# A change to a kernel

A Trainium2 kernel in raw Bass. Each change is traced through the code before it is run; then its result is given, and at the end why.

## The inputs

From the reference program:

~~~python
kernel_name = 'mk_audio_tower_d1_tok_audfeat2048_r4_778e33'
~~~

The reference program's inputs, by name, type and shape:

~~~text
x: float32 [64, 125, 64]
L0_tok_W: float32 [1024, 512]
L0_tok_b: float32 [512]
L0_tok_g1: float32 [1024]
L0_tok_b1: float32 [1024]
L0_tok_g2: float32 [512]
L0_tok_b2: float32 [512]
L0_attn_w_gate: float32 [2816, 512]
L0_attn_g_gate: float32 [512]
L0_attn_w_down: float32 [512, 1408]
L0_attn_g_down: float32 [1408]
L0_ffn_router_w: float32 [32, 512]
L0_ffn_w_gate: float32 [32, 512, 192]
L0_ffn_w_up: float32 [32, 512, 192]
L0_ffn_w_down: float32 [32, 192, 512]
~~~

## The kernel

This version passes the check below. Parts that the changes do not touch are left out, as marked.

~~~python
import concourse.bass as bass
from concourse import mybir
from contextlib import ExitStack
F32 = mybir.dt.float32
F32R = mybir.dt.float32r
BF16 = mybir.dt.bfloat16
F16 = mybir.dt.float16
I32 = mybir.dt.int32
ALU = mybir.AluOpType
ACT = mybir.ActivationFunctionType
AX = mybir.AxisListType
NB, NPATCH, TIN, FEAT = 64, 7, 16, 64
TOK = NB * NPATCH
NG, G = 4, TOK // 4
KIN = TIN * FEAT
KC = KIN // 128
D = 512
DC = D // 128
I1 = 1408
IC = I1 // 128
NE, TOPK, IE = 32, 8, 192
P = 128
LIST = 32
NL = 96
ROW = D + NE
ROWS = P + TOK
IH = IE // 2
WG = 2 * 4 * IE
WCOLS = WG + 2 * D
MAGIC = 1.5 * 2.0 ** 23
QUANT_MAGIC = MAGIC + 0x3E00
R = 12
NLIST = 8
EPS6, EPS5 = 1e-6, 1e-5
N_ROOTS = 6 * NG
def wait(eng, sem, value):
    if isinstance(value, int) and value <= 0:
        return
    eng.wait_ge(sem, value)
class Tile:
    def __init__(self, t):
        self.t, self.slot, self.two, self.four = t, t % R, t % 2, t % 4
    def upto(self, d=0):
        return self.t + d + 1
    def loaded(self):
        return 16 * (self.t // R + 1)
    def gathered(self):
        return 16 * (self.t // 4 + 1)
    def added(self):
        return 16 * (self.t // 2 + 1)
class Quad:
    def __init__(self, k, i):
        self.k, self.i, self.two, self.four = k, i, i, i
    def upto(self, d=0):
        return 2 * self.k + (NE + self.i + d + 1)
    def first_list(self):
        return NLIST * self.k + 4 * self.i
    def lists(self, u):
        return R * self.k + (NE + 4 * self.i + u + 1)
    def slot_of(self, u):
        return (NE + 4 * self.i + u) % R
    def loaded(self, u):
        return 16 * self.k + 16 * ((NE + 4 * self.i + u) // R + 1)
    def gathered(self):
        return 16 * self.k + 16 * (NE // 4 + 1)
def pairs_of(eng, pairs_i, table_ready):
    eng.wait_ge(table_ready, 2)
    n_pairs = eng.value_load(pairs_i[0:1, 0:1], min_val=1, max_val=11)
    with eng.Fori(0, n_pairs) as k:
        yield k, n_pairs
def program(nc, x, w_tok, vecs, gb1, w_in, w_down, g_down, w_router, we_gate_up, we_down, out):
    rows_dram = nc.dram_tensor("token_rows", (ROWS, ROW), F32).ap()
    acc_dram = [nc.dram_tensor(f"sum{n}", (ROWS, D), F32).ap() for n in range(2)]
    ctx = ExitStack()
    with ctx:
        def sb(name, shape, dt):
            return ctx.enter_context(nc.sbuf_tensor(name, shape, dt))
        def sem(name):
            return ctx.enter_context(nc.semaphore(name))
# ... lines 80 to 83 left out
        def early(cols):
            at[0] += cols
            assert at[0] <= 12 * D
            return scrap[:, at[0] - cols:at[0]]
# ... lines 88 to 102 left out
        def after(cols):
            spare[0] += cols
            assert spare[0] <= DC * I1
            return w_t32[:, spare[0] - cols:spare[0]]
# ... lines 107 to 131 left out
        part = [h, scrap[0:G, 0:NG * D].rearrange("p (g d) -> p g d", g=NG)]
# ... lines 133 to 153 left out
        before = ranked[0:G, :].bitcast(BF16).rearrange("p (g t) -> p g t", g=NG)
# ... lines 155 to 190 left out
        sought = sb("sought", [128, NL // 4], F32)
        gate_w = sb("gate_w", [128, 2], F32)
        pick = sb("pick", [NE, 2, 128], F16)
        owns = sb("owns", [128, 2, NE], F32)
# ... lines 195 to 200 left out
        ps = ctx.enter_context(nc.psum_tensor("ps", [128, 8, 512], F32))
        def bank(b, n=1):
            return ps[:, b:b + n, :].rearrange("p b c -> p (b c)")
        def q2t_parts(g):
            b = 6 if g < 3 else 0
            return ((0, 9), bank(b)), ((9, IC), bank(b + 1))
        def q1t_part(g):
            return ps[:, (4, 4, 7, 6)[g], 0:DC * G // 2]
        def z_bank(g):
            return bank(7 if g < 3 else 2)[0:G, :]
        def low_half(t):
            return t.bitcast(F16)[:, 0::2]
        def patch_bank(g, c):
            b = (0, 6)[g % 2]
            return ps[:, b + c // 4, (c % 4) * G:(c % 4 + 1) * G]
        def gate_up_of(n):
            return slots[n][:, 0:WG].rearrange("p (n c i) -> p n c i", n=2, c=4)
        def down_of(n):
            return slots[n][0:IH, WG:WCOLS].rearrange("p (c d) -> p c d", c=2)
# ... lines 220 to 228 left out
        ld_got = [sem(f"ld_got{n}") for n in range(4)]
        added = [sem(f"added{n}") for n in range(2)]
        ld_part = [sem(f"ld_part{n}") for n in range(3)]
        dve_chain = sem("dve_chain")
        pool_chain = sem("pool_chain")
# ... lines 234 to 274 left out
        logit_read = sem("logit_read")
        max_ready = sem("max_ready")
        exp_ready = sem("exp_ready")
        gate_ready = sem("gate_ready")
        rows_out = sem("rows_out")
        sums_ready = sem("sums_ready")
        gather_go = sem("gather_go")
        scatter_go = sem("scatter_go")
        mask_ready = sem("mask_ready")
        rank_done = sem("rank_done")
        flip_ready = sem("flip_ready")
        count_ready = sem("count_ready")
        place_ready = sem("place_ready")
        over_ready = sem("over_ready")
        start_done = sem("start_done")
        owner_ready = sem("owner_ready")
        tables_done = sem("tables_done")
        table_ready = sem("table_ready")
        table_read = sem("table_read")
        pick_ready = sem("pick_ready")
        owns_ready = sem("owns_ready")
        weight_ready = sem("weight_ready")
        where_ready = sem("where_ready")
        spread_done = sem("spread_done")
        total_ready = sem("total_ready")
        place_done = sem("place_done")
        hit_ready = sem("hit_ready")
        idx_ready = sem("idx_ready")
        add_ready = sem("add_ready")
        gu_done = sem("gu_done")
        xt_done = sem("xt_done")
        xt_ready = sem("xt_ready")
        silu_ready = sem("silu_ready")
        hid_ready = sem("hid_ready")
        ht_done = sem("ht_done")
        ht_ready = sem("ht_ready")
        y_done = sem("y_done")
        y_ready = sem("y_ready")
        fin_ready = sem("fin_ready")
        out_done = sem("out_done")
        act_out_done = sem("act_out_done")
        block = ctx.enter_context(nc.Block())
        we_down_v = we_down.rearrange("e (p c) d -> e p (c d)", c=2)
        ABS_COLS = (slice(0, 8), slice(8, 8 + DC))
        ABS_PART = [0, 3, 6, 9, 11, 14, 17, 20, 22]
        WIN_PART = [0, 6, 11, 17, 22]
        DOWN_PART = [0, 3, 6, 9, 11]
        win_v = w_in.rearrange("p (b d) -> p b d", b=22)
        wdown_v = w_down.rearrange("p (c d) -> p c d", c=IC)
        out_v = out.rearrange("b n d -> (b n) d")
        def bcast(v, n):
            return v.rearrange("(a n) -> a n", a=1).broadcast_to([G, n])
        def store(eng, g, n_pairs, done):
            eng.wait_ge(fin_ready, 4 * n_pairs + g)
            eng.dma_start(out_v[g * G:(g + 1) * G, :], part[0][:, g, :]).then_inc(done, 16)
        @block.sync
        def _(sp):
            def load_x(g):
                sp.dma_start(xt[:, g, :], x[g * G:(g + 1) * G, :]).then_inc(ld_x[g], 16)
            def load_down_piece(m):
                a, b = DOWN_PART[m], DOWN_PART[m + 1]
                sp.dma_start(w_down_raw[:, a:b, :], wdown_v[:, a:b, :]).then_inc(ld_wdown[m], 16)
# ... lines 337 to 342 left out
            def load_in_piece(n):
                a, b = WIN_PART[n], WIN_PART[n + 1]
                sp.dma_start(w_in_raw[:, a:b, :], win_v[:, a:b, :]).then_inc(ld_win[n], 16)
# ... lines 346 to 361 left out
            def load_gate_up(e, n):
                sp.dma_start(slots[n][:, 0:WG], we_gate_up[e, :, :]).then_inc(ld_gu[n], 16)
            def load_down(e, n):
                sp.dma_start(slots[n][0:IH, WG:WCOLS], we_down_v[e, :, :]).then_inc(ld_dn[n], 16)
            def load_expert(t):
                load_gate_up(t, t)
                load_down(t, t)
# ... lines 369 to 394 left out
            for t in range(R, NE):
                sp.wait_ge(gu_done, t - R + 1)
                load_gate_up(t, t % R)
                sp.wait_ge(y_done, t - R + 1)
                load_down(t, t % R)
            for k, n_pairs in pairs_of(sp, pairs_i, table_ready):
                for n in range(NLIST):
# ... lines 402 to 404 left out
                    load_gate_up(bass.ds(e, 1), s)
                    sp.wait_ge(y_done, R * k + (NE - R + n + 1))
                    load_down(bass.ds(e, 1), s)
            for g in (0, 2):
                store(sp, g, n_pairs, out_done)
            sp.wait_ge(out_done, 16 * 2)
        @block.gpsimd
        def _(pool):
            chain = [0]
            def link(ins):
                chain[0] += 1
                ins.then_inc(pool_chain, 1)
                pool.wait_ge(pool_chain, chain[0])
            link(nc.gpsimd.memset(ones[:, :], 1.0))
            link(nc.gpsimd.memset(ident[:, :], 0.0))
            link(nc.gpsimd.affine_select(out=ident[:, :], in_=ident[:, :], compare_op=ALU.not_equal, fill=1.0,
                                         base=0, pattern=[[-1, 128]], channel_multiplier=1))
            link(nc.gpsimd.tensor_copy(ident16[:, :], ident[:, :]))
            nc.gpsimd.tensor_copy(ident_h[:, :], ident[:, :])
            link(nc.gpsimd.memset(minus_half[:, :], -0.5))
            nc.gpsimd.memset(minus_one[:, :], -1.0)
            nc.gpsimd.memset(magic[:, :], QUANT_MAGIC)
            nc.gpsimd.memset(neg_magic[:, :], -MAGIC)
            nc.gpsimd.memset(unshift[:, :], -1536.0)
            nc.gpsimd.memset(zeros[:, :], 0.0).then_inc(consts, 1)
            roots = [0]
            def root(count=1):
                for _ in range(count):
                    n = roots[0]
                    roots[0] += 1
                    pool.wait_ge(root_ready, n + 1)
                    nc.gpsimd.tensor_tensor(root_out[:, n:n + 1], root_in[:, n:n + 1], minus_half[:, :], ALU.pow
                                            ).then_inc(root_done, 1)
            def affine(g):
                if g == 0:
                    pool.wait_ge(bc_ready, 3)
                pool.wait_ge(norm_ready, g + 1)
                link(nc.gpsimd.tensor_tensor(h[:, g, :], h[:, g, :], g2_bc[:, :], ALU.mult))
                nc.gpsimd.tensor_tensor(h[:, g, :], h[:, g, :], b2_bc[:, :], ALU.add).then_inc(affine_ready, 1)
            def down_gain(g):
                if g == 0:
                    pool.wait_ge(ld_late, 32)
                pool.wait_ge(swi_ready, g + 1)
                if g >= 2:
                    pool.wait_ge(q2t_done, g - 1)
                nc.gpsimd.tensor_tensor(swg[:, g % 2, :], swi[:, g % 2, :], gdn_bc[:, :], ALU.mult).then_inc(swg_ready, 1)
            root()
            link(nc.gpsimd.memset(before[:, :, :], 1.0))
            nc.gpsimd.affine_select(out=before[:, :, :], in_=before[:, :, :], compare_op=ALU.is_gt, fill=-1.0,
                                    base=0, pattern=[[-G, NG], [1, TOK]], channel_multiplier=-1).then_inc(consts, 1)
            link(nc.gpsimd.memset(before_e[:, :], 1.0))
            nc.gpsimd.affine_select(out=before_e[:, :], in_=before_e[:, :], compare_op=ALU.is_gt, fill=0.0,
                                    base=0, pattern=[[1, NE]], channel_multiplier=-1).then_inc(consts, 1)
            nc.gpsimd.memset(ones16[:, :], 1.0).then_inc(consts, 1)
            nc.gpsimd.memset(neg16[:, :], -1.0).then_inc(consts, 1)
            for t, pattern, base, mult in ((iota_e, [[0, 1]], 0, 1), (iota_e16, [[0, 1]], 0, 1), (iota_t, [[1, NL]], 0, 0),
                                           (trow, [[1, TOK]], P, 0), (iota_p, [[0, 1]], 0, 1), (iota_p2, [[0, 1]], 0, 2)):
                nc.gpsimd.iota(t[:, :], pattern=pattern, base=base, channel_multiplier=mult,
                               allow_small_or_imprecise_dtypes=True).then_inc(consts, 1)
            def levels_down(m):
                if m == 0:
                    pool.wait_ge(tot_read, 2)
                w = w_down_raw[:, DOWN_PART[m]:DOWN_PART[m + 1], :]
                nc.gpsimd.tensor_scalar(w, w, wscale[:, 1:2], MAGIC, ALU.mult, ALU.add).then_inc(pool_level_ready, 1)
            root()
            root()
# ... lines 471 to 477 left out
            root()
            affine(2)
            root()
            affine(3)
            root()
            for m in range(4):
                levels_down(m)
            root()
            for g in range(NG):
                down_gain(g)
                root()
            root(NG)
            def gather(m):
                s = m.four
                pool.wait_ge(idx_ready, m.upto())
                if isinstance(m, Quad) and not isinstance(m.k, int):
                    pool.wait_ge(hid_ready, m.upto(-2))
                else:
                    wait(pool, hid_ready, m.upto(-4))
                pool.sem_inc(gather_go, 1)
                nc.gpsimd.indirect_dma_start(got[:, s, :], None, rows_dram[:, :],
                                             bass.IndirectOffsetOnAxis(ap=idx[:, s:s + 1], axis=0)
                                             ).then_inc(ld_got[s], 16)
            def scatter(m):
                pool.wait_ge(y_ready, m.upto())
                pool.wait_ge(add_ready, m.upto())
                if m.t >= 2:
                    pool.wait_ge(added[m.two], m.added() - 16)
                pool.sem_inc(scatter_go, 1)
                nc.gpsimd.indirect_dma_start(acc_dram[m.two][:, :],
                                             bass.IndirectOffsetOnAxis(ap=add_idx[:, m.four:m.four + 1], axis=0),
                                             y[:, m.four, :], None, compute_op=ALU.add).then_inc(added[m.two], 16)
            pool.wait_ge(rows_out, 16 * (NG + 2))
            for t in range(3):
                gather(Tile(t))
            pool.wait_ge(sums_ready, 16 * (2 * NG + 2))
            for t in range(NE):
                if t + 3 < NE:
                    gather(Tile(t + 3))
                elif t + 3 < NE + 2:
                    gather(Quad(0, t + 3 - NE))
                if t:
                    scatter(Tile(t - 1))
            scatter(Tile(NE - 1))
            for n, halves in ((0, ((0, 4),)), (1, ((0, 2), (2, 4)))):
                pool.wait_ge(added[n], 16 * (NE // 2))
                for a, b in halves:
                    pool.dma_start(part[n][:, a:b, :], acc_dram[n][P + a * G:P + b * G, :].rearrange("(g p) d -> p g d", g=b - a)
                                   ).then_inc(ld_part[a // 2 + n], 16)
            pool.wait_ge(ld_part[0], 16)
            for g in range(NG):
                if g % 2 == 0:
                    pool.wait_ge(ld_part[1 + g // 2], 16)
                nc.gpsimd.tensor_tensor(part[0][:, g, :], part[0][:, g, :], part[1][:, g, :], ALU.add).then_inc(total_ready, 1)
            for k, n_pairs in pairs_of(pool, pairs_i, table_ready):
                for i in range(2):
                    gather(Quad(k + 1, i))
            for i in range(2):
                pool.wait_ge(ld_got[i], 16 * n_pairs + 16 * (NE // 4 + 1))
        @block.scalar
        def _(act):
            act.dma_start(vec_row, vecs.rearrange("(a n) -> a n", a=1)).then_inc(ld_vec, 16)
            act.dma_start(gb_c[:, :], gb1).then_inc(ld_patch, 16)
            def spread(n):
                act.wait_ge(bc_done, n + 1)
                dst = (bias_bc, g2_bc, b2_bc, gin_bc)[n]
                nc.scalar.activation(dst[:, :], bank(2 + n)[0:G, :], ACT.Copy).then_inc(bc_ready, 1)
            def patch_half(g):
                act.wait_ge(t1_done, g + 1)
                if g == 0:
                    act.wait_ge(ld_patch, 16)
                if g >= 2:
                    act.wait_ge(tok_done, g - 1)
                for c in range(KC // 2):
                    last = nc.scalar.activation(patch_t[g % 2][:, c, :], patch_bank(g, c), ACT.Identity,
                                                scale=gb_c[:, c:c + 1], bias=gb_c[:, KC + c:KC + c + 1])
                last.then_inc(patch_act, 1)
            def prepare(n, func):
                nc.scalar.activation(warm_out[:, n:n + 1], ones[0:1, 0:1], func)
            scrapped = []
            def scrap(sem_, count):
                if scrapped:
                    act.wait_ge(*scrapped.pop())
                scrapped.append((sem_, count))
            def abs_in(n):
                act.wait_ge(ld_win[n // 2], 16)
                a, b = ABS_PART[n], ABS_PART[n + 1]
                scrap(abs_in_ready, n + 1)
                nc.scalar.activation(junk[:, 0:(b - a) * D], w_in_raw[:, a:b, :].rearrange("p b d -> p (b d)"), ACT.Abs,
                                     accum_out=abs_sum[:, n:n + 1]).then_inc(abs_in_ready, 1)
            def abs_down(m):
                act.wait_ge(ld_wdown[m], 16)
                a, b = DOWN_PART[m], DOWN_PART[m + 1]
                scrap(abs_down_ready, m + 1)
                nc.scalar.activation(junk[:, 0:(b - a) * D], w_down_raw[:, a:b, :].rearrange("p c d -> p (c d)"), ACT.Abs,
                                     accum_out=abs_sum[:, 8 + m:9 + m]).then_inc(abs_down_ready, 1)
            def copy_q1t(g):
                act.wait_ge(q1t_done, g + 1)
                nc.scalar.activation(q1_t[:, :, g * G:(g + 1) * G],
                                     q1t_part(g).bitcast(F16).rearrange("p (c t) -> p c t", c=DC),
                                     ACT.Identity, scale=1024.0, bias=unshift[:, 0:1]).then_inc(q1t_ready, 1)
            def sign_in(n):
                act.wait_ge(level_ready, n + 1)
                nc.scalar.activation(w_t4[:, :, 2 * n * 128:(2 * n + 2) * 128].rearrange("p c (b q) -> p b c q", b=2),
                                     w_in_raw[:, 2 * n:2 * n + 2, :].rearrange("p b (c q) -> p b c q", c=DC), ACT.Sign,
                                     bias=neg_magic[:, 0:1]).then_inc(wt_ready, 1)
            def sign_down(m):
                act.wait_ge(pool_level_ready, m + 1)
                a, b = DOWN_PART[m], DOWN_PART[m + 1]
                nc.scalar.activation(wd_t[:, a:b, :], w_down_raw[:, a:b, :], ACT.Sign, bias=neg_magic[:, 0:1]
                                     ).then_inc(wd_ready, 1)
            def silu1(g):
                act.wait_ge(gate_done, g + 1)
                act.wait_ge(scales_ready, g + 1)
                if g >= 2:
                    act.wait_ge(swg_ready, g - 1)
                nc.scalar.activation(swi[:, g % 2, :], bank(0, 3)[0:G, 0:I1], ACT.Silu, scale=deq[:, g:g + 1]
                                     ).then_inc(sig_ready, 1)
# ... lines 596 to 626 left out
            def square2(g):
                act.wait_ge(swi_ready, g + 1)
                scrap(ssq2_ready, g + 1)
                nc.scalar.activation(junk[0:G, 0:I1], swi[:, g % 2, :], ACT.Square, accum_out=ssq[:, 4 + g:5 + g]
                                     ).then_inc(ssq2_ready, 1)
            def scale2(g):
                act.wait_ge(fscale_ready, g + 1)
                nc.scalar.activation(swg[:, g % 2, :], swg[:, g % 2, :], ACT.Identity, scale=fscale[:, g:g + 1],
                                     bias=magic[0:G, 0:1]).then_inc(scaled_ready, 1)
            def copy_q2t(g):
                act.wait_ge(q2t_done, g + 1)
                if g:
                    act.wait_ge(q2t_ready, g)
                for (a, b), src in q2t_parts(g):
                    last = nc.scalar.activation(q2_t[:, a:b, g * G:(g + 1) * G],
                                                src[:, 0:(b - a) * G // 2].bitcast(F16).rearrange("p (c t) -> p c t", t=G),
                                                ACT.Identity, scale=1024.0, bias=unshift[:, 0:1])
                last.then_inc(q2t_ready, 1)
            def copy_xrt(g):
                act.wait_ge(xrt_done, g + 1)
                if g >= 2:
                    act.wait_ge(logit_done, g - 1)
                nc.scalar.activation(xr_t[:, g % 2, :, :], bank(3 + g % 2)[:, 0:DC * G].rearrange("p (c t) -> p c t", c=DC),
                                     ACT.Copy).then_inc(xrt_ready, 1)
# ... lines 651 to 678 left out
            def x_turned(m):
                act.wait_ge(xt_done, m.upto())
                nc.scalar.activation(x_t[:, m.two, :, :], bank(2 + m.two).rearrange("p (c t) -> p c t", c=4), ACT.Copy
                                     ).then_inc(xt_ready, 1)
            def silu(m):
                wait(act, hid_ready, m.upto(-1))
                nc.scalar.activation(sg[:, :], bank(m.two)[:, 0:IE], ACT.Silu).then_inc(silu_ready, 1)
            def y_out(m):
                act.wait_ge(y_done, m.upto())
                if m.t >= 4:
                    act.wait_ge(added[m.two], m.added() - 32)
                nc.scalar.activation(y[:, m.four, :], bank(4 + m.two), ACT.Copy).then_inc(y_ready, 1)
            def y_list_out(m):
                act.wait_ge(y_done, m.lists(3))
                nc.scalar.activation(y_list[:, m.i, :], bank(4 + m.i), ACT.Copy).then_inc(y_ready, 1)
            x_turned(Tile(0))
            for t in range(NE):
                m = Tile(t)
                act.wait_ge(gu_done, t + 1)
                silu(m)
                if t + 1 < NE:
                    x_turned(Tile(t + 1))
                if t:
                    y_out(Tile(t - 1))
            y_out(Tile(NE - 1))
            for k, n_pairs in pairs_of(act, pairs_i, table_ready):
                two = [Quad(k, 0), Quad(k, 1)]
                for m in two:
                    x_turned(m)
                for m in two:
                    act.wait_ge(gu_done, m.lists(3))
                    silu(m)
                for m in two:
                    y_list_out(m)
            for g in (1, 3):
                store(act, g, n_pairs, act_out_done)
            act.wait_ge(act_out_done, 16 * 2)
        @block.tensor
        def _(pe):
            def transpose_patch(g):
                pe.wait_ge(xhat_ready, g + 1)
                if g >= 2:
                    pe.wait_ge(patch_act, g - 1)
                    pe.wait_ge(patch_dve, g - 1)
                for c in range(KC):
                    last = nc.tensor.transpose(patch_bank(g, c), xt[:, g, c::KC], ident[0:G, 0:G])
                last.then_inc(t1_done, 1)
            def spread_row(n):
                if n == 0:
                    pe.wait_ge(ld_vec, 16)
                nc.tensor.matmul(bank(2 + n)[0:G, :], ones[0:1, 0:G], vec_row[:, n * D:(n + 1) * D], start=True, stop=True
                                 ).then_inc(bc_done, 1)
            def tok_product(g, first, end):
                acc = bank(2 + g % 2)[0:G, :]
                if first == 0:
                    pe.wait_ge(patch_act, g + 1)
                    pe.wait_ge(patch_dve, g + 1)
                    if g < 2:
                        pe.wait_ge(bc_ready, g + 1)
                    else:
                        pe.wait_ge(tok_read, g - 1)
                for c in range(first, end):
# ... lines 741 to 758 left out
            def total(which):
                if which == 0:
                    pe.wait_ge(abs_in_ready, 8)
                else:
                    pe.wait_ge(abs_down_ready, DC)
                    pe.wait_ge(bc_ready, 4)
                nc.tensor.matmul(bank(5)[:, ABS_COLS[which]], ones[:, :], abs_sum[:, ABS_COLS[which]], start=True, stop=True
                                 ).then_inc(tot_done, 1)
            def gate_product(g):
                if g == 0:
                    pe.wait_ge(tok_read, NG)
                else:
                    pe.wait_ge(sig_ready, g)
                pe.wait_ge(q1t_ready, g + 1)
                products(g, 0).then_inc(gate_done, 1)
            def value_product(g):
                if g == 0:
                    pe.wait_ge(q1t_ready, 2)
                    pe.wait_ge(tot_read, 2)
                else:
                    pe.wait_ge(swi_ready, g)
                products(g, 1).then_inc(value_done, 1)
# ... lines 781 to 813 left out
            def transpose_row(g):
                pe.wait_ge(row_ready, g + 1)
                if g >= 2:
                    pe.wait_ge(xrt_ready, g - 1)
                for c in range(DC):
                    last = nc.tensor.transpose(bank(3 + g % 2)[:, c * G:(c + 1) * G], rows[:, g, c * 128:(c + 1) * 128],
                                               ident[0:G, 0:G])
                last.then_inc(xrt_done, 1)
            def logits_product(g):
                pe.wait_ge(xrt_ready, g + 1)
                if g == 0:
                    pe.wait_ge(ld_late, 32)
                if g >= 2:
                    pe.wait_ge(logit_read, g - 1)
                for c in range(DC):
                    last = nc.tensor.matmul(bank(5 + g % 2)[0:G, 0:NE], xr_t[:, g % 2, c, :], rw_t[:, c, :], start=c == 0, stop=c == DC - 1)
                last.then_inc(logit_done, 1)
# ... lines 831 to 883 left out
            def place_row(m):
                pe.wait_ge(idx_ready, m.upto(-1))
                nc.tensor.matmul(bank(7)[:, 0:TOK], ident16[0:NE, m.t:m.t + 1].broadcast_to([NE, 128]), place[:, :],
                                 start=True, stop=True).then_inc(place_done, 1)
            def place_lists(m):
                pe.wait_ge(idx_ready, m.upto(-1))
                pe.wait_ge(pick_ready, 2 * m.k + (m.i + 1))
                nc.tensor.matmul(bank(7)[:, TOK:TOK + NE], pick[:, m.i, :], ident_h[0:NE, 0:NE], start=True, stop=True)
                nc.tensor.matmul(bank(7)[:, 0:TOK], pick[:, m.i, :], place[:, :], start=True, stop=True).then_inc(place_done, 1)
            def gate_up(m):
                wg = gate_up_of(m.slot)
                pe.wait_ge(xt_ready, m.upto())
                pe.wait_ge(ld_gu[m.slot], m.loaded())
                wait(pe, hid_ready, m.upto(-2))
                dst = bank(m.two)[:, 0:2 * IE].rearrange("p (n i) -> p n i", n=2)
                for c in range(4):
                    last = nc.tensor.matmul(dst, x_t[:, m.two, c, :], wg[:, :, c, :], start=c == 0, stop=c == 3)
                last.then_inc(gu_done, 1)
            def gate_up_lists(m):
                pe.wait_ge(xt_ready, m.upto())
                pe.wait_ge(hid_ready, m.upto(-2))
                for c in range(4):
                    for u in range(4):
                        n, rows_ = m.slot_of(u), slice(u * LIST, (u + 1) * LIST)
                        if c == 0:
                            pe.wait_ge(ld_gu[n], m.loaded(u))
                        last = nc.tensor.matmul(bank(m.two)[rows_, 0:2 * IE].rearrange("p (n i) -> p n i", n=2),
                                                x_t[:, m.two, c, rows_], gate_up_of(n)[:, :, c, :], start=c == 0, stop=c == 3)
                        if c == 3:
                            last.then_inc(gu_done, R - NLIST + 1 if m.i == 1 and u == 3 else 1)
            def transpose_x(m):
                pe.wait_ge(ld_got[m.four], m.gathered())
                wait(pe, xt_ready, m.upto(-2))
                for c in range(4):
                    last = nc.tensor.transpose(bank(2 + m.two)[:, c * P:(c + 1) * P], got[:, m.four, c:D:4], ident[:, :])
                last.then_inc(xt_done, 1)
            def down(m):
                wd = down_of(m.slot)
                pe.wait_ge(ht_ready, m.upto())
                pe.wait_ge(ld_dn[m.slot], m.loaded())
                wait(pe, y_ready, m.upto(-2))
                for c in range(2):
                    last = nc.tensor.matmul(bank(4 + m.two), h_t[:, m.two, c, :], wd[:, c, :], start=c == 0, stop=c == 1)
                last.then_inc(y_done, 1)
            def down_lists(m):
                pe.wait_ge(ht_ready, m.upto())
                pe.wait_ge(y_ready, m.upto(-2))
                for c in range(2):
                    for u in range(4):
                        n, rows_ = m.slot_of(u), slice(u * LIST, (u + 1) * LIST)
                        if c == 0:
                            pe.wait_ge(ld_dn[n], m.loaded(u))
                        last = nc.tensor.matmul(bank(4 + m.two)[rows_, :], h_t[:, m.two, c, rows_], down_of(n)[:, c, :],
                                                start=c == 0, stop=c == 1)
                        if c == 1:
                            last.then_inc(y_done, R - NLIST + 1 if m.i == 1 and u == 3 else 1)
            def transpose_h(m):
                pe.wait_ge(hid_ready, m.upto())
                wait(pe, ht_ready, m.upto(-1))
                for c in range(2):
                    last = nc.tensor.transpose(bank(6)[0:IH, c * P:(c + 1) * P], hid[:, m.two, c::2], ident[:, :])
                last.then_inc(ht_done, 1)
            def spread_lists(two):
                for g in range(NG):
                    for m in two:
                        if g == 0:
                            pe.wait_ge(y_ready, m.upto())
                            pe.wait_ge(where_ready, 2 * m.k + (m.i + 1))
                        last = nc.tensor.matmul(bank(g)[0:G, :], where[:, m.i, g * G:(g + 1) * G], y_list[:, m.i, :],
                                                start=m.i == 0, stop=m.i == 1)
                    last.then_inc(spread_done, 1)
            def list_starts():
                pe.wait_ge(over_ready, 1)
                nc.tensor.matmul(bank(6)[0:NE, 2 * P:2 * P + 1], before_e[:, :], n_over[:, :], start=True, stop=True)
                nc.tensor.matmul(bank(6)[0:1, 2 * P + 1:2 * P + 2], n_over[:, :], ones[0:NE, 0:1], start=True, stop=True
                                 ).then_inc(start_done, 1)
            def list_tables():
                pe.wait_ge(owner_ready, 1)
                nc.tensor.matmul(bank(6)[:, 2 * P:2 * P + NL], ones16[:, :], shift[:, :], start=True, stop=True)
                nc.tensor.matmul(bank(6)[0:1, 2 * P + NL:2 * P + 2 * NL], iota_e16[:, :], owner[:, :], start=True, stop=True
                                 ).then_inc(tables_done, 1)
            def keep_busy(count):
                for _ in range(count):
                    nc.tensor.matmul(bank(3)[:, 0:TOK], ident16[0:G, :], before[:, 0, :], start=True, stop=True)
            keep_busy(8)
            pe.wait_ge(place_ready, 1)
            for t, b in ((0, 7), (1, 4), (2, 5)):
                nc.tensor.matmul(bank(b)[:, 0:TOK], ident16[0:NE, t:t + 1].broadcast_to([NE, 128]), place[:, :],
                                 start=True, stop=True).then_inc(place_done, 1)
            keep_busy(14)
            transpose_x(Tile(0))
            pe.wait_ge(idx_ready, 3)
            for t in range(NE):
                if t + 3 < NE:
                    place_row(Tile(t + 3))
                elif t + 3 < NE + 2:
                    place_lists(Quad(0, t + 3 - NE))
                gate_up(Tile(t))
                if t == 4:
                    pe.wait_ge(ht_ready, t)
                    list_starts()
                if t == 7:
                    pe.wait_ge(ht_ready, t)
                    list_tables()
                if t + 1 < NE:
                    transpose_x(Tile(t + 1))
                if t:
                    down(Tile(t - 1))
                if t == 4:
                    pe.wait_ge(table_read, 1)
                if t == 7:
                    pe.wait_ge(table_ready, 2)
                transpose_h(Tile(t))
            down(Tile(NE - 1))
            for k, n_pairs in pairs_of(pe, pairs_i, table_ready):
                a, b = Quad(k, 0), Quad(k, 1)
                pe.wait_ge(fin_ready, 4 * k + 3)
                transpose_x(a)
                gate_up_lists(a)
                transpose_x(b)
                gate_up_lists(b)
                transpose_h(a)
                place_lists(Quad(k + 1, 0))
                down_lists(a)
                transpose_h(b)
                place_lists(Quad(k + 1, 1))
                down_lists(b)
                spread_lists((a, b))
        @block.vector
        def _(dve):
            chain = [0]
            def link(ins):
                chain[0] += 1
                ins.then_inc(dve_chain, 1)
                dve.wait_ge(dve_chain, chain[0])
            def moments(src, n, slot=0):
                for c in range(n // 512):
                    ins = nc.vector.bn_stats(stats[:, c, :], src[:, c * 512:(c + 1) * 512])
                link(ins)
                link(nc.vector.bn_aggr(mv[:, slot, :], stats[:, 0:n // 512, :].rearrange("p c s -> p (c s)")))
            powers = [0]
            def power(src, scale, eps):
                return get_power(ask_power(src, scale, eps))
            def ask_power(src, scale, eps):
                n = powers[0]
                powers[0] += 1
                nc.vector.tensor_scalar(root_in[:, n:n + 1], src, scale, eps, ALU.mult, ALU.add).then_inc(root_ready, 1)
                return n
            def get_power(n):
                dve.wait_ge(root_done, n + 1)
                return root_out[:, n:n + 1]
            def norm_patch(g):
                dve.wait_ge(ld_x[g], 16)
                moments(xt[:, g, :], KIN)
                rstd = power(mv[:, 0, 1:2], 1.0, EPS6)
                nc.vector.tensor_scalar(xt[:, g, :], xt[:, g, :], mv[:, 0, 0:1], rstd[:, 0:1], ALU.subtract, ALU.mult
                                        ).then_inc(xhat_ready, 1)
            def patch_half(g):
# ... lines 1042 to 1046 left out
                for c in range(KC // 2, KC):
                    last = nc.vector.tensor_scalar(patch_t[g % 2][:, c, :], patch_bank(g, c), gb_c[:, c:c + 1],
                                                   gb_c[:, KC + c:KC + c + 1], ALU.mult, ALU.add)
                last.then_inc(patch_dve, 1)
            def quant_scale(which, g, norm):
                n = 4 * which + g
                link(nc.vector.tensor_scalar(amax[:, n:n + 1], amax[:, n:n + 1], norm[:, 0:1], EPS5, ALU.mult, ALU.max))
                link(nc.vector.reciprocal(qscale[:, :], amax[:, n:n + 1]))
                return nc.vector.tensor_scalar(fscale[:, g:g + 1], qscale[:, :], 127.0, norm[:, 0:1], ALU.mult, ALU.mult)
            def token_sum(g):
                dve.wait_ge(tok_done, g + 1)
                if g == 0:
                    dve.wait_ge(bc_ready, 1)
                nc.vector.tensor_tensor(h[:, g, :], bank(2 + g % 2)[0:G, :], bias_bc[:, :], ALU.add).then_inc(tok_read, 1)
            def token_norm(g):
                dve.wait_ge(tok_read, g + 1)
                moments(h[:, g, :], D)
                rstd = power(mv[:, 0, 1:2], 1.0, EPS6)
                nc.vector.tensor_scalar(h[:, g, :], h[:, g, :], mv[:, 0, 0:1], rstd[:, 0:1], ALU.subtract, ALU.mult
                                        ).then_inc(norm_ready, 1)
            def quantise1(g):
# ... lines 1068 to 1077 left out
                link(quant_scale(0, g, get_power(n)))
                nc.vector.tensor_scalar(work, work, fscale[:, g:g + 1], QUANT_MAGIC, ALU.mult, ALU.add).then_inc(q1_ready, 1)
            def weight_scale(which, size, nth):
                dve.wait_ge(tot_done, nth)
                w = slice(which, which + 1)
                link(nc.vector.tensor_reduce(abs_tot[:, w], bank(5)[:, ABS_COLS[which]], AX.X, ALU.add))
                link(nc.vector.tensor_scalar(wmean[:, w], abs_tot[:, w], 1.0 / size, EPS5, ALU.mult, ALU.max))
                nc.vector.reciprocal(wscale[:, w], wmean[:, w]).then_inc(tot_read, 1)
                dve.wait_ge(tot_read, nth)
            def product_scale(g):
                nc.vector.tensor_scalar(deq[:, g:g + 1], amax[:, g:g + 1], 1.0 / 127.0, wmean[0:G, 0:1], ALU.mult, ALU.mult
                                        ).then_inc(scales_ready, 1)
            def levels(n):
                w = w_in_raw[:, 2 * n:2 * n + 2, :]
                nc.vector.tensor_scalar(w, w, wscale[:, 0:1], MAGIC, ALU.mult, ALU.add).then_inc(level_ready, 1)
            def value_part(g):
                v = swi[:, g % 2, :]
                dve.wait_ge(value_done, g + 1)
                dve.wait_ge(sig_ready, g + 1)
                nc.vector.scalar_tensor_tensor(v, bank(3, 3)[0:G, 0:I1], deq[:, g:g + 1], v, ALU.mult, ALU.mult
                                               ).then_inc(swi_ready, 1)
# ... lines 1099 to 1132 left out
            def ask_norm2(g):
                dve.wait_ge(ssq2_ready, g + 1)
                norm2[g] = ask_power(ssq[:, 4 + g:5 + g], 1.0 / I1, EPS6)
            def factor2(g):
                n = 4 + g
                dve.wait_ge(swg_ready, g + 1)
                link(nc.vector.tensor_reduce(amax[:, n:n + 1], swg[:, g % 2, :], AX.X, ALU.max, apply_absolute_value=True))
                quant_scale(1, g, get_power(norm2[g])).then_inc(fscale_ready, 1)
            def residual(g):
                dve.wait_ge(z_done, g + 1)
                link(nc.vector.tensor_scalar(deq2[:, :], amax[:, 4 + g:5 + g], 1.0 / 127.0, wmean[0:G, 1:2],
                                             ALU.mult, ALU.mult))
                nc.vector.scalar_tensor_tensor(h[:, g, :], z_bank(g), deq2[:, 0:1], h[:, g, :], ALU.mult, ALU.add
                                               ).then_inc(z_read, 1)
                dve.wait_ge(z_read, g + 1)
            def row_norm(g):
                moments(h[:, g, :], D, g)
                return ask_power(mv[:, g, 1:2], 1.0, EPS5)
            def row(g, n):
                nc.vector.tensor_scalar(rows[:, g, 0:D], h[:, g, :], mv[:, g, 0:1], get_power(n), ALU.subtract, ALU.mult
                                        ).then_inc(row_ready, 1)
            def top(g):
                dve.wait_ge(logit_done, g + 1)
                row = logits[:, g, :]
                nc.vector.tensor_copy(row, bank(5 + g % 2)[0:G, 0:NE]).then_inc(logit_read, 1)
                dve.wait_ge(logit_read, g + 1)
                link(nc.vector.max(top8[:, :], row))
                nc.vector.tensor_scalar(neg_max[:, g:g + 1], top8[:, 0:1], -1.0, None, ALU.mult).then_inc(max_ready, 1)
                link(nc.vector.match_replace(zapped[:, :], top8[:, :], row, -3.0e38))
                nc.vector.tensor_tensor(mask[:, g, :], zapped[:, :], row, ALU.not_equal).then_inc(mask_ready, 1)
# ... lines 1163 to 1199 left out
            rank = bank(0)[0:NE, 0:TOK]
            nc.vector.tensor_scalar(count[:, :], rank[:, 0:1], -1.0, -2.0 * P, ALU.mult, ALU.add).then_inc(count_ready, 1)
            dve.wait_ge(flip_ready, 1)
            link(nc.vector.scalar_tensor_tensor(rank_pm[:, :], rank, float(P), mask_pm[:, :], ALU.add, ALU.mult))
            dve.wait_ge(count_ready, 1)
            nc.vector.scalar_tensor_tensor(place[:, :], rank_pm[:, :], count[:, 0:1], trow[0:NE, :], ALU.add, ALU.add
                                           ).then_inc(place_ready, 1)
            def find(m, b=7):
                s = m.four
                mine = iota_p2[:, 0:1]
                if isinstance(m, Quad):
                    q = 2 * m.k + m.i
                    mine = sought[:, q:q + 1] if isinstance(q, int) else sought[:, bass.ds(q, 1)]
                dve.wait_ge(place_done, m.upto())
                if isinstance(m, Quad):
                    nc.vector.tensor_copy(owns[:, m.i, :], bank(7)[:, TOK:TOK + NE]).then_inc(owns_ready, 1)
                nc.vector.scalar_tensor_tensor(hit[:, :], bank(b)[:, 0:TOK], mine, trow[:, :], ALU.is_equal, ALU.mult,
                                               accum_out=idx_f[:, s:s + 1]).then_inc(hit_ready, 1)
                dve.wait_ge(hit_ready, m.upto())
                nc.vector.tensor_scalar(idx[:, s:s + 1], idx_f[:, s:s + 1], iota_p[:, 0:1], None, ALU.max).then_inc(idx_ready, 1)
            def keep(m):
                s = m.four
                if m.t >= 4:
                    dve.wait_ge(added[m.two], m.added() - 32)
                nc.vector.tensor_copy(add_idx[:, s:s + 1], idx[:, s:s + 1]).then_inc(add_ready, 1)
            def weigh(m, gate):
                dve.wait_ge(silu_ready, m.upto())
                wait(dve, ht_done, m.upto(-2))
                nc.vector.scalar_tensor_tensor(hid[:, m.two, :], bank(m.two)[:, IE:2 * IE], gate, sg[:, :],
                                               ALU.mult, ALU.mult).then_inc(hid_ready, 1)
            def turn_back(m):
                dve.wait_ge(ht_done, m.upto())
                nc.vector.tensor_copy(h_t[:, m.two, :, :], bank(6)[0:IH, 0:2 * P].rearrange("p (c t) -> p c t", c=2)
                                      ).then_inc(ht_ready, 1)
            def list_counts():
                link(nc.vector.tensor_scalar(n_over[:, :], count[:, :], 1.0 / LIST, 0.5 - 0.5 / LIST, ALU.mult, ALU.add))
                link(nc.vector.tensor_scalar(n_over[:, :], n_over[:, :], MAGIC, -MAGIC, ALU.add, ALU.add))
                nc.vector.tensor_scalar(n_over[:, :], n_over[:, :], 0.0, None, ALU.max).then_inc(over_ready, 1)
            def list_owners():
                dve.wait_ge(start_done, 1)
                link(nc.vector.tensor_scalar(pairs_f[:, :], bank(6)[0:1, 2 * P + 1:2 * P + 2], 0.125, 0.4375, ALU.mult, ALU.add))
                nc.vector.tensor_copy(start[:, :], bank(6)[0:NE, 2 * P:2 * P + 1]).then_inc(table_read, 1)
                dve.wait_ge(table_read, 1)
                link(nc.vector.tensor_scalar(pairs_f[:, :], pairs_f[:, :], MAGIC, -MAGIC, ALU.add, ALU.add))
                nc.vector.tensor_scalar(pairs_i[:, :], pairs_f[:, :], 1.0, None, ALU.max).then_inc(table_ready, 1)
                link(nc.vector.tensor_scalar(t_a[:, :], iota_t[:, :], start[:, 0:1], None, ALU.subtract))
# ... lines 1246 to 1250 left out
            def pick_lists(m):
                n = m.first_list()
                cols = slice(n, n + 4) if isinstance(n, int) else bass.ds(n, 4)
                nc.vector.tensor_copy(pick[:, m.i, :].rearrange("e (n o) -> e n o", o=LIST),
                                      owner[:, cols].rearrange("e (n o) -> e n o", o=1).broadcast_to([NE, 4, LIST])
                                      ).then_inc(pick_ready, 1)
            def list_sought():
                dve.wait_ge(tables_done, 1)
                for u in range(4):
                    rows_ = slice(u * LIST, (u + 1) * LIST)
                    nc.vector.tensor_scalar(sought[rows_, :], bank(6)[rows_, 2 * P + u:2 * P + NL:4], iota_p2[rows_, 0:1],
                                            2.0 * (P - u * LIST), ALU.add, ALU.add)
                nc.vector.tensor_copy(owner_row[:, :], bank(6)[0:1, 2 * P + NL:2 * P + 2 * NL]).then_inc(table_ready, 1)
                dve.wait_ge(table_ready, 2)
            for t, b in ((0, 7), (1, 4), (2, 5)):
                find(Tile(t), b)
            for t in range(NE):
                m = Tile(t)
                dve.wait_ge(ld_got[m.four], m.gathered())
                weigh(m, got[:, m.four, D + t:D + t + 1])
                if t + 3 < NE:
                    find(Tile(t + 3))
                elif t + 3 < NE + 2:
                    find(Quad(0, t + 3 - NE))
                if t == 3:
                    list_counts()
                if t == 4:
                    list_owners()
                if t == 7:
                    list_sought()
                    for i in range(2):
                        pick_lists(Quad(0, i))
                    nc.vector.tensor_copy(pairs_f[:, :], pairs_i[:, :]).then_inc(fin_ready, 3)
                turn_back(m)
                keep(m)
            for k, n_pairs in pairs_of(dve, pairs_i, table_ready):
                two = [Quad(k, 0), Quad(k, 1)]
                for m in two:
                    nc.vector.tensor_scalar(where[:, m.i, :], trow[:, :], idx_f[:, m.i:m.i + 1], None, ALU.is_equal
                                            ).then_inc(where_ready, 1)
                    dve.wait_ge(where_ready, 2 * k + (m.i + 1))
                    pick_lists(Quad(k + 1, m.i))
                for m in two:
                    dve.wait_ge(ld_got[m.four], m.gathered())
                    dve.wait_ge(owns_ready, 2 * k + (m.i + 1))
                    nc.vector.scalar_tensor_tensor(gate_junk[:, m.i, :], got[:, m.four, D:ROW], 1.0, owns[:, m.i, :],
                                                   ALU.mult, ALU.mult, accum_out=gate_w[:, m.i:m.i + 1]).then_inc(weight_ready, 1)
                    dve.wait_ge(weight_ready, 2 * k + (m.i + 1))
                    weigh(m, gate_w[:, m.i:m.i + 1])
                for m in two:
                    turn_back(m)
                    find(Quad(k + 1, m.i))
                dve.wait_ge(total_ready, NG)
                for g in range(NG):
                    dve.wait_ge(spread_done, 4 * k + (g + 1))
                    last = nc.vector.tensor_tensor(part[0][:, g, :], part[0][:, g, :], bank(g)[0:G, :], ALU.add)
                    last.then_inc(fin_ready, 1)
                dve.wait_ge(fin_ready, 4 * k + 7)
def laid_out(x, w_tok, b_tok, g1, b1, g2, b2, w_in, g_in, w_down, g_down, w_router, we_gate, we_up, we_down):
    import numpy as np
    return {
        "in_x": x[:, 0:NPATCH * TIN, :].reshape(TOK, KIN),
        "in_tok_w": w_tok,
        "in_vecs": np.concatenate([b_tok, g2, b2, g_in]),
        "in_gb1": np.concatenate([g1.reshape(128, KC), b1.reshape(128, KC)], axis=1),
        "in_mlp_w_in": w_in.reshape(22, 128, DC, 128).transpose(3, 0, 2, 1).reshape(128, 22 * D),
        "in_mlp_w_down": w_down.T.reshape(IC, 128, D).transpose(1, 0, 2).reshape(128, IC * D),
        "in_mlp_g_down": g_down,
        "in_router_w": w_router.T.reshape(DC, 128, NE).transpose(1, 0, 2).reshape(128, DC * NE),
        "in_ffn_gate_up": np.concatenate([w.reshape(NE, P, 4 * IE) for w in (we_gate, we_up)], axis=2),
        "in_ffn_w_down": we_down,
    }
_ARGS = ["x", "L0_tok_W", "L0_tok_b", "L0_tok_g1", "L0_tok_b1", "L0_tok_g2", "L0_tok_b2", "L0_attn_w_gate",
         "L0_attn_g_gate", "L0_attn_w_down", "L0_attn_g_down", "L0_ffn_router_w", "L0_ffn_w_gate", "L0_ffn_w_up",
         "L0_ffn_w_down"]
def kernel(**inputs):
    import concourse.bacc as bacc
# ... lines 1328 to 1331 left out
    for name, a in laid_out(*[np.asarray(inputs[n]) for n in _ARGS]).items():
        arrays[name] = np.ascontiguousarray(a)
        args.append(nc.dram_tensor(name, a.shape, mybir.dt.from_np(a.dtype), kind="ExternalInput").ap())
    out = nc.dram_tensor("out_0", (NB, NPATCH, D), F32, kind="ExternalOutput").ap()
# ... lines 1336 to 1339 left out
~~~

## The check

Each version is built for the chip and then run in the instruction-level simulator with its race detector on. The run must end, and the outputs must be finite and agree with the reference within bounds. A version can fail by a data race, a semaphore race, a deadlock, NaN or inf, wrong values, a read of memory that it has not written, or a refusal by the build. The simulator fills memory that was never written with NaN and refuses most reads of bytes that still belong to an earlier tile.

## Change 1, to the kernel above

~~~diff
--- before.py
+++ after.py
@@ -297,6 +297,7 @@
         where_ready = sem("where_ready")
         spread_done = sem("spread_done")
         total_ready = sem("total_ready")
+        cleared = sem("cleared")
         place_done = sem("place_done")
         hit_ready = sem("hit_ready")
         idx_ready = sem("idx_ready")
@@ -524,14 +525,12 @@
                 for a, b in halves:
                     pool.dma_start(part[n][:, a:b, :], acc_dram[n][P + a * G:P + b * G, :].rearrange("(g p) d -> p g d", g=b - a)
                                    ).then_inc(ld_part[a // 2 + n], 16)
-            pool.wait_ge(ld_part[0], 16)
-            for g in range(NG):
-                if g % 2 == 0:
-                    pool.wait_ge(ld_part[1 + g // 2], 16)
-                nc.gpsimd.tensor_tensor(part[0][:, g, :], part[0][:, g, :], part[1][:, g, :], ALU.add).then_inc(total_ready, 1)
+            pool.sem_inc(cleared, 1)
             for k, n_pairs in pairs_of(pool, pairs_i, table_ready):
                 for i in range(2):
                     gather(Quad(k + 1, i))
+                pool.wait_ge(total_ready, 4 * k + 4)
+                nc.gpsimd.memset(part[1][:, :, :], 0.0).then_inc(cleared, 1)
             for i in range(2):
                 pool.wait_ge(ld_got[i], 16 * n_pairs + 16 * (NE // 4 + 1))
         @block.scalar
@@ -700,7 +699,6 @@
                     x_turned(Tile(t + 1))
                 if t:
                     y_out(Tile(t - 1))
-            y_out(Tile(NE - 1))
             for k, n_pairs in pairs_of(act, pairs_i, table_ready):
                 two = [Quad(k, 0), Quad(k, 1)]
                 for m in two:
@@ -999,8 +997,8 @@
                 a, b = Quad(k, 0), Quad(k, 1)
                 pe.wait_ge(fin_ready, 4 * k + 3)
                 transpose_x(a)
+                transpose_x(b)
                 gate_up_lists(a)
-                transpose_x(b)
                 gate_up_lists(b)
                 transpose_h(a)
                 place_lists(Quad(k + 1, 0))
@@ -1283,6 +1281,10 @@
                     nc.vector.tensor_copy(pairs_f[:, :], pairs_i[:, :]).then_inc(fin_ready, 3)
                 turn_back(m)
                 keep(m)
+            m = Tile(NE - 1)
+            dve.wait_ge(y_done, m.upto())
+            dve.wait_ge(added[m.two], m.added() - 32)
+            nc.vector.tensor_copy(y[:, m.four, :], bank(4 + m.two)).then_inc(y_ready, 1)
             for k, n_pairs in pairs_of(dve, pairs_i, table_ready):
                 two = [Quad(k, 0), Quad(k, 1)]
                 for m in two:
@@ -1296,11 +1298,18 @@
                     nc.vector.scalar_tensor_tensor(gate_junk[:, m.i, :], got[:, m.four, D:ROW], 1.0, owns[:, m.i, :],
                                                    ALU.mult, ALU.mult, accum_out=gate_w[:, m.i:m.i + 1]).then_inc(weight_ready, 1)
                     dve.wait_ge(weight_ready, 2 * k + (m.i + 1))
-                    weigh(m, gate_w[:, m.i:m.i + 1])
-                for m in two:
-                    turn_back(m)
-                    find(Quad(k + 1, m.i))
-                dve.wait_ge(total_ready, NG)
+                weigh(two[0], gate_w[:, 0:1])
+                turn_back(two[0])
+                weigh(two[1], gate_w[:, 1:2])
+                find(Quad(k + 1, 0))
+                turn_back(two[1])
+                find(Quad(k + 1, 1))
+                dve.wait_ge(cleared, k + 1)
+                for n in range(3):
+                    dve.wait_ge(ld_part[n], 16)
+                for g in range(NG):
+                    nc.vector.tensor_tensor(part[0][:, g, :], part[0][:, g, :], part[1][:, g, :], ALU.add).then_inc(total_ready, 1)
+                dve.wait_ge(total_ready, 4 * k + 4)
                 for g in range(NG):
                     dve.wait_ge(spread_done, 4 * k + (g + 1))
                     last = nc.vector.tensor_tensor(part[0][:, g, :], part[0][:, g, :], bank(g)[0:G, :], ALU.add)
~~~

### Trace

1. The hunks, in diff order.
- Semaphore `cleared` is new.
- Pool: the four adds of `part[1]` into `part[0]` and their `ld_part` waits go. In come `pool.sem_inc(cleared, 1)` and, per trip, a wait on `total_ready` and a memset of `part[1]` that increments `cleared`.
- ACT: `y_out(Tile(NE - 1))` goes, with its waits on `y_done` 32 and `added[1]`.
- PE: `transpose_x(b)` moves ahead of `gate_up_lists(a)`; bank 3, `xt_done`.
- DVE, before the loop: a copy of bank 5 into `y[:, 3, :]`, incrementing `y_ready`.
- DVE, in the loop: `weigh`, `turn_back` and `find` are interleaved anew. Waits on `cleared` and `ld_part`, and four adds incrementing `total_ready`, come in.

2. `cleared` and `part[1]`. In trip 0 DVE waits for `cleared` 1, which comes from the Pool `sem_inc`, and for `ld_part[0..2]` at 16. The loads use indices `a // 2 + n`: 0, then 1 and 2, so all three increments exist. DVE's adds bring `total_ready` to 4. Pool waits for 4, clears, and `cleared` becomes 2. Trip 1 waits for 2 and adds zeros, which is harmless. At trip k the waits are `k + 1` against k completed memsets plus one, and `4 * k + 4` against 4(k+1) adds. The memset cannot start before the adds that read `part[1]` have finished, nor the next adds before the memset. A trailing memset after the last trip reads nothing, and stores take `part[0]`. This handshake closes in both directions.

3. Operands. The memset targets `part[1]`, a view of `scrap` on partitions 0 to G-1, in SBUF, legal for Pool. The DVE adds take two SBUF inputs starting at partition 0. The `y` copy reads PSUM and writes SBUF, legal for DVE. `part[0]` is updated by the first adds, then by the bank adds after `dve.wait_ge(total_ready, 4 * k + 4)`; the first adds of the next trip follow `dve.wait_ge(fin_ready, 4 * k + 7)`. That is ordered.

4. Does the earlier `transpose_x(b)` overwrite bank 3 or stall? At k=0, i=1 it waits for `xt_ready` 32+1-2+1 = 32, the tile count before the quads, so nothing from quad a is required. `ld_got[1]` comes from `gather(Quad(0, 1))`, issued before the loop. At k≥1, bank 3 was last used by `spread_lists`, g=3, read by DVE; `fin_ready` 4k+3 covers all four reads of the trip before. `x_t[:, 1]` was last read by matmuls that PE completes in order before the new transpose's `xt_done`. It closes.

5. Does the new DVE order deadlock? Trip 0: `weigh(a)` gives `hid_ready` 33. PE has run both gate-up groups (waits 32 at i=0 by `upto(-2)` = 31, at i=1 = 32), so it transposes h for a: `ht_done` 33. `turn_back(a)` gives `ht_ready` 33. `place_lists(Quad(1, 0))` needs `idx_ready` 34 and `pick_ready` 3, both already available from the finds before the loop and from `pick_lists` at the trip's head. `down_lists(a)` needs `ht_ready` 33. `weigh(b)` gives 34, letting `transpose_h(b)` run after `ht_ready` 33. `find(Quad(1, 0))` has `place_done` 35 and gives `idx_ready` 35, which `place_lists(Quad(1, 1))` needs. `turn_back(b)` then has `ht_done` 34. No cycle appears; later trips add 2 to each number.
Pool's gathers for k+1 need `hid_ready` 2k+33 and 2k+34, and `idx_ready`, all given before DVE waits on `cleared`. Closed too.

6. The moved evacuation of tile 31. Its bank is 4+1 = 5, the slot of `y` is 31 % 4 = 3. `added[1]` must reach 16*16-32 = 224, which is 14 scatters, through tile 27, the earlier user of slot 3. The data access is covered. `down_lists(b)` writes bank 5 after `y_ready` 32.

7. `y_ready` now has two incrementing engines. Can ACT's `y_list_out` increment precede DVE's? It waits for `y_done` 36, after `down_lists(a)`, which waits for `ht_ready` 33 from a `turn_back` that DVE issues after the copy. VectorE is strict FIFO by the Trainium skill's TensorE page, so that side is ordered by the later DVE result.

8. The other side: is ACT's `y_out(Tile(30))`, the intended 31st increment, ordered before DVE's copy?
- PE at t=31: `down(Tile(30))` gives `y_done` 31, then `transpose_h(Tile(31))`. After the loop `down(Tile(31))` waits `y_ready` at `upto(-2)` = 31-2+1 = 30, which only needs `y_out(Tile(29))`. Then `y_done` is 32.
- DVE: `weigh` of tile 31 waits `silu_ready` 32. ACT issues `silu(31)` before `y_out(30)`, so this says nothing of `y_out(30)`. `turn_back(31)` waits `ht_done` 32, and `keep(31)` waits `added[1]` 224. The copy waits `y_done` 32 and 224 again.
- `added[1]` counts odd tiles only, and 224 ends at tile 27. No wait reaches `y_out(30)`.
ACT's `y_out(30)` itself waits for `y_done` 31 and `added[0]` 224 (tile 26), so it can lag.

9. Who waits on 31? Pool's `scatter(Tile(30))` has `pool.wait_ge(y_ready, m.upto())` = 31 and then sends `y[:, 2, :]`, which `y_out(30)` writes. With `y_ready` at 30, DVE's increment from tile 31 can make it 31 while ACT is still writing slot 2. PE's `down_lists(a)` also waits for 31 before writing bank 4, which `y_out(30)` reads. Before the change both increments came from ACT in program order, so 31 always meant tile 30. Now one wait value can be met by either of two unordered increments. This is a true fault on the printed lines, whichever increment lands first in a run.

10. Weighing. Steps 2 to 6 show no deadlock, no unwritten read and no illegal operand. The fault of steps 8 and 9 is a count that different increments can meet. The stale-slot data race on `y[:, 2, :]` follows from the same count and ranks second, since it needs the wait to pass early, whereas the unordered pair of increments on `y_ready` exists on every schedule. The race detector is expected to report the semaphore first.

Verdict before the run: it fails with a semaphore race (chance of passing: 7 in 100).

### Result

The version failed with a semaphore race.

~~~text
SemaphoreRace: DVE (I-3698) increments semaphore 231:y_ready from 31 to 32 and is not ordered after Pool (I-985)'s wait for it >= 31, which can be met by Activation (I-1484) (incremented it to 31) and also by this update: on hardware the wait may pass after either.
~~~

## Trying a fix

Steps 8 and 9 found this: DVE's copy of tile 31 raises `y_ready` from 31 to 32 unordered with Activation's 31st increment, which Pool's wait for 31 counts. The copy must wait for `y_ready` 31; that keeps it on DVE and leaves `scatter` unchanged.

~~~diff
--- before.py
+++ after.py
@@ -1283,4 +1283,5 @@
                 keep(m)
             m = Tile(NE - 1)
+            dve.wait_ge(y_ready, m.upto(-1))
             dve.wait_ge(y_done, m.upto())
             dve.wait_ge(added[m.two], m.added() - 32)
~~~

`m.upto(-1)` is 31, so DVE's increment follows the one of `y_out(Tile(30))`, and 31 again means tile 30 for Pool and for `down_lists(a)`. `y_out(Tile(30))` needs only `y_done` 31 and `added[0]` 224, neither of which waits for the copy, so no cycle forms. The remaining risk is ACT's later increment to 33, ordered only through `ht_ready` 33, or a fault elsewhere in the change that this one hid. Chance of passing: 88 in 100.

The patched version passed the check.

The run confirms that `dve.wait_ge(y_ready, m.upto(-1))` cures the fault and that no other one hid behind it in the check; the patched version was not run on a chip. It gives up the overlap of DVE's copy of tile 31 with `y_out(Tile(30))`. One correction to the forecast: "ordered only through `ht_ready` 33" is false, since `pick_ready` 3 and `hid_ready` 33 also order that increment.

## Why change 1 failed

The rule: an increment that a wait for at least a count did not count is safe when it is ordered after that wait, or after the increments which the wait counted; ordered after neither, it races where it can meet the wait in place of a counted one. It follows from what a count is: a total does not tell which engine raised it. Before the change ACT's program order gave the second kind of order.

A chip could be harmed: the Trainium skill's architecture page says engines synchronize only through semaphores, so Pool could send slot 2 before ACT has written it (not run).

The trace in hindsight. The trace's forecast was right. Steps 8 and 9 decided it, with the correct pair, wait value and slot. One false detail: step 5 says gate-up "waits 32 at i=0"; `upto(-2)` for `Quad(0, 0)` is 31, and 32 belongs to i=1. The conclusion there is unaffected. Step 9 also lists PE's wait for 31 in `down_lists(a)`; that write of bank 4 was not at risk, since PE first waits in `gate_up_lists(a)` for `xt_ready` 33, which ACT raises after `y_out(Tile(30))`. The second fault named, the possible early read of `y[:, 2, :]`, comes from the same count, and the patched version removes it with the first. That version keeps the `cleared` handshake, the early `transpose_x(b)` and the new DVE order, which supports steps 2 to 5 in the simulator.

To carry over. When one increment of a counted semaphore moves to another engine, check every wait on that count: each increment that the wait does not count, moved or left in place, and that can meet the wait in place of a counted one, must be ordered after the wait, or after the increments which that wait counted. Otherwise add a wait that orders it, as the patch does, or give the moved increment its own semaphore, on which the waits that need it then wait, and lower the later counts.
